# A change to a kernel

A Trainium2 kernel in raw Bass. Each change is traced through the code before it is run; then its result is given, and at the end why.

## The inputs

From the reference program:

~~~python
kernel_name = 'mk_adj_preln_d4_adj_r2_8a1602'
~~~

The reference program's inputs, by name, type and shape:

~~~text
x: float32 [64, 128, 256]
adj: float32 [128, 128]
L0_gnn_Wq: float32 [256, 256]
L0_gnn_Wk: float32 [256, 256]
L0_gnn_Wv: float32 [256, 256]
L1_gnn_Wq: float32 [256, 256]
L1_gnn_bq: float32 [256]
L1_gnn_Wk: float32 [256, 256]
L1_gnn_bk: float32 [256]
L1_gnn_Wv: float32 [256, 256]
L1_gnn_bv: float32 [256]
L1_gnn_Wo: float32 [256, 256]
L1_gnn_bo: float32 [256]
L2_gnn_W: float32 [256, 256]
L2_gnn_a: float32 [512, 1]
L2_gnn_beta: float32 [1]
L3_gnn_weight: float32 [256, 256]
L3_gnn_bias: float32 [256]
~~~

## The kernel

This version passes the check below.

~~~python
from contextlib import ExitStack
import concourse.bass as bass
from concourse import mybir
ALU = mybir.AluOpType
ACT = mybir.ActivationFunctionType
F32 = mybir.dt.float32
F32R = mybir.dt.float32r
AX_X = mybir.AxisListType.X
def four_layer_graph_kernel(nc, x, adj, L0_gnn_Wq, L0_gnn_Wk, L0_gnn_Wv,
                            L1_gnn_Wq, L1_gnn_bq, L1_gnn_Wk, L1_gnn_bk, L1_gnn_Wv, L1_gnn_bv,
                            L1_gnn_Wo, L1_gnn_bo, L2_gnn_W, L2_gnn_a, L2_gnn_beta,
                            L3_gnn_weight, L3_gnn_bias, out):
    B, N, D = x.shape
    P = 128
    GB = 4
    G = B // GB
    C = D // P
    GN = GB * N
    GD = GB * D
    H = 8
    HD = D // H
    R = P // HD
    PB = 2
    NP = B // PB
    EPS = 1e-05
    ALPHA = 0.2
    BIG = 1000000000.0
    TINY = 1e-30
    assert N == P and GN == 512 and C == 2 and R == 4
    ctx = ExitStack()
    with ctx:
        def sb(name, shape, dt=F32):
            return ctx.enter_context(nc.sbuf_tensor(name, shape, dt))
        def sem(name):
            return ctx.enter_context(nc.semaphore(name))
        ps = ctx.enter_context(nc.psum_tensor("ps", [P, 8, 512], F32))
        xs = sb("xs", [P, B * D])
        adj_n = sb("adj_n", [P, N])
        ident = sb("ident", [P, P])
        ones = sb("ones", [P, P])
        maskb = sb("maskb", [P, N])
        beta_i = sb("beta_i", [P, N])
        beta_c = sb("beta_c", [P, 1])
        deg = sb("deg", [P, 1])
        deg_pos = sb("deg_pos", [P, 1])
        deg_safe = sb("deg_safe", [P, 1])
        deg_pow = sb("deg_pow", [P, 1])
        dis = sb("dis", [P, 1])
        adj_s = sb("adj_s", [P, N])
        norm_adj_t = sb("norm_adj_t", [P, N])
        expo = sb("expo", [P, GB])
        eps_c = sb("eps_c", [P, GB])
        bo_row = sb("bo_row", [P, D])
        b3_row = sb("b3_row", [P, D])
        bq_c = sb("bq_c", [P, C])
        bqs_c = sb("bqs_c", [P, C])
        bk_c = sb("bk_c", [P, C])
        bv_c = sb("bv_c", [P, C])
        bv_rep = sb("bv_rep", [P, C, P])
        a_row = sb("a_row", [P, 2, D])
        wq0 = sb("wq0", [P, C, D])
        wk0 = sb("wk0", [P, C, D])
        wv0 = sb("wv0", [P, C, D])
        wstage = sb("wstage", [P, 4, C * D])
        w_o = sb("w_o", [P, C, D])
        w2x = sb("w2x", [P, C, D + 2])
        w2c = sb("w2c", [P, C, 2])
        w2junk = sb("w2junk", [P, D])
        w2rep = sb("w2rep", [P, C, P])
        m_hi, m_lo = sb("m_hi", [P, C, D], F32R), sb("m_lo", [P, C, D], F32R)
        v0_hi, v0_lo = sb("v0_hi", [P, C, D], F32R), sb("v0_lo", [P, C, D], F32R)
        q1_hi, q1_lo = sb("q1_hi", [P, C, D], F32R), sb("q1_lo", [P, C, D], F32R)
        k1_hi, k1_lo = sb("k1_hi", [P, C, D], F32R), sb("k1_lo", [P, C, D], F32R)
        v1_hi, v1_lo = sb("v1_hi", [P, C, D], F32R), sb("v1_lo", [P, C, D], F32R)
        o1_hi, o1_lo = sb("o1_hi", [P, C, D], F32R), sb("o1_lo", [P, C, D], F32R)
        w3_hi, w3_lo = sb("w3_hi", [P, C, D], F32R), sb("w3_lo", [P, C, D], F32R)
        w2_hi, w2_lo = sb("w2_hi", [P, C, D + 2], F32R), sb("w2_lo", [P, C, D + 2], F32R)
        s2_hi, s2_lo = sb("s2_hi", [P, C, P], F32R), sb("s2_lo", [P, C, P], F32R)
        st = sb("st", [P, GB, 6])
        st_seen = sb("st_seen", [P, 1])
        mv = sb("mv", [P, GB, 2])
        neg_mean = sb("neg_mean", [P, GB])
        veps = sb("veps", [P, GB])
        rstd = sb("rstd", [P, 2, GB])
        nmr = sb("nmr", [P, 2, GB])
        xn = sb("xn", [P, GB, D])
        h_t = sb("h_t", [P, C, GN])
        h_hi = sb("h_hi", [P, C, GN], F32R)
        h_lo = sb("h_lo", [P, C, GN], F32R)
        buf_a = sb("buf_a", [P, C, GN])
        buf_b = sb("buf_b", [P, C, GN])
        vals = sb("vals", [P, 2, GB, D])
        rel = sb("rel", [P, GN])
        rel2 = sb("rel2", [P, GN])
        nrm = sb("nrm", [P, GB])
        rnrm = sb("rnrm", [P, GB])
        sc = wstage[:].rearrange("p (b r) m -> p (b r m)", b=PB).rearrange(
            "p (b r f n) -> p b r f n", b=PB, r=R, f=C)
        mx = sb("mx", [P, PB, R * C])
        pr = sb("pr", [P, 2, PB, R, C, N])
        sums = sb("sums", [P, PB, R * C])
        rinv = sb("rinv", [P, PB, R * C])
        pr_t = sb("pr_t", [P, 2, R, N])
        o_hi = sb("o_hi", [P, C, PB * N], F32R)
        o_lo = sb("o_lo", [P, C, PB * N], F32R)
        s1 = sb("s1", [P, GB])
        e2 = sb("e2", [P, GB, N])
        p2 = sb("p2", [P, GB, N])
        p2_t = sb("p2_t", [P, GB, N])
        elu1 = [pr[:, 0, k].rearrange("p r f n -> p (r f n)") for k in range(2)]
        mx2 = sb("mx2", [P, GB])
        sum2 = sb("sum2", [P, GB])
        ri2 = sb("ri2", [P, GB])
        hn = [pr[:, 1, k].rearrange("p r f n -> p (r f n)").rearrange("p (b d) -> p b d", b=GB) for k in range(2)]
        a_hi = sb("a_hi", [P, 2, C, GN], F32R)
        a_lo = (h_hi, h_lo)
        v_hi, v_lo = [a_hi[:, k].rearrange("p c n -> p (c n)") for k in range(2)]
        rel_hi, rel_lo = [t[:].rearrange("p c n -> p (c n)") for t in (o_hi, o_lo)]
        A_BANK = (5, 2)
        sems = {}
        def S(name):
            if name not in sems:
                sems[name] = sem(name)
            return sems[name]
        w_in, w_in2, x_in, x_out = S("w_in"), S("w_in2"), S("x_in"), S("x_out")
        su_pool, su_dve, su_pe, su_hi, su_lo = S("su_pool"), S("su_dve"), S("su_pe"), S("su_hi"), S("su_lo")
        bn_done, stat_ready, veps_done = S("bn_done"), S("stat_ready"), S("veps_done")
        rstd_done, nmr_ready = S("rstd_done"), S("nmr_ready")
        xn_ready, turned, ht_ready, hi_ready, lo_ready = S("xn_ready"), S("turned"), S("ht_ready"), S("hi_ready"), S("lo_ready")
        def xg(g, b=0, nb=GB):
            return xs[:, bass.ds(g * GD + b * D, nb * D)]
        def bc(ap, reps):
            return ap.unsqueeze(1).broadcast_to([P, reps, N])
        def bcol(ap, cols):
            return ap.unsqueeze(2).broadcast_to([P, ap.shape[1], cols])
        def flat(ap):
            return ap.rearrange("p a n -> p (a n)")
        def f32(ap):
            return ap.bitcast(F32)
        def rows(w):
            return w.rearrange("(c p) f -> p c f", p=P)
        loads = [(wq0[:], rows(L0_gnn_Wq)), (wk0[:], rows(L0_gnn_Wk)), (wv0[:], rows(L0_gnn_Wv)), (adj_n[:], adj)]
        loads2 = [(t[:], v.rearrange("(c p) -> p c", p=P)) for t, v in
                  ((bq_c, L1_gnn_bq), (bk_c, L1_gnn_bk), (bv_c, L1_gnn_bv))]
        loads2 += [(t[:], v.partition_broadcast(P)) for t, v in
                   ((bo_row, L1_gnn_bo), (b3_row, L3_gnn_bias), (beta_c, L2_gnn_beta))]
        loads2 += [(w_o[:], rows(L1_gnn_Wo))]
        loads2 += [(wstage[:, i].rearrange("p (c f) -> p c f", c=C), rows(w))
                   for i, w in enumerate((L1_gnn_Wq, L1_gnn_Wk, L1_gnn_Wv, L3_gnn_weight))]
        loads2 += [(w2x[:, :, 0:D], rows(L2_gnn_W))]
        loads2 += [(a_row[:], L2_gnn_a.rearrange("(t f) o -> (o t) f", t=2).partition_broadcast(P))]
        staged = [(q1_hi, q1_lo), (k1_hi, k1_lo), (v1_hi, v1_lo), (w3_hi, w3_lo)]
        block = ctx.enter_context(nc.Block())
        @block.sync
        def _(sp):
            def load_x(g):
                sp.dma_start(xg(g).rearrange("p (b d) -> p b d", b=GB),
                             x[bass.ds(g * GB, GB)].rearrange("b n d -> n b d")).then_inc(x_in, 16)
            load_x(0)
            with nc.allow_non_contiguous_dma(reason="bias columns"):
                for dst, src in loads:
                    sp.dma_start(dst, src).then_inc(w_in, 16)
                sp.wait_ge(x_in, 16)
                load_x(1)
                for dst, src in loads2:
                    sp.dma_start(dst, src).then_inc(w_in2, 16)
            with sp.Fori(2, G) as g:
                sp.wait_ge(x_in, g * 16)
                load_x(g)
            with sp.Fori(0, G - 1) as g:
                sp.wait_ge(S("fin3"), g + 1)
                sp.dma_start(out[bass.ds(g * GB, GB)].rearrange("b n d -> n b d"),
                             xg(g).rearrange("p (b d) -> p b d", b=GB)).then_inc(x_out, 16)
            for i in range(2):
                sp.wait_ge(S("fin3"), G + i)
                sp.dma_start(out[bass.ds((G - 1) * GB + PB * i, PB)].rearrange("b n d -> n b d"),
                             xg(G - 1, PB * i, PB).rearrange("p (b d) -> p b d", b=PB)).then_inc(x_out, 16)
            sp.wait_ge(x_out, 16 * (G + 1))
        @block.tensor
        def _(pe):
            def proj_t(bank, w_hi, w_lo, part):
                h = h_hi if part == "hi" else h_lo
                for f in range(C):
                    for w in ((w_hi, w_lo) if part == "hi" else (w_hi,)):
                        for c in range(C):
                            m = pe.matmul(ps[:, bank + f, :], w[:, c, f * P:(f + 1) * P], h[:, c, :],
                                          start=(part == "hi" and w is w_hi and c == 0),
                                          stop=(part == "lo" and c == C - 1), skip_group_check=True)
                return m
            def proj_n(o, hs, cols, w_hi, w_lo):
                for i, (h, w) in enumerate(((hs[0], w_hi), (hs[0], w_lo), (hs[1], w_hi))):
                    for c in range(C):
                        m = pe.matmul(o, h[:, c, cols], w[:, c, :], start=(i == 0 and c == 0),
                                      stop=(i == 2 and c == C - 1), skip_group_check=True)
                return m
            def nodes(b):
                return slice(b * N, (b + 1) * N)
            def half_bank(bank, b):
                return ps[:, bank + b // 2, (b % 2) * D:(b % 2 + 1) * D]
            def turn(n, bank):
                pe.wait_ge(xn_ready, n + 1)
                for c in range(C):
                    for b in range(GB):
                        m = pe.transpose(ps[:, bank + c, nodes(b)], xn[:, b, c * P:(c + 1) * P], ident[:])
                m.then_inc(turned, 1)
            pe.wait_ge(su_pool, 1)
            pe.wait_ge(w_in, 16 * len(loads))
            for dc in range(C):
                for ec in range(C):
                    m = pe.matmul(ps[:, dc, 0:D], wq0[:, ec, dc * P:(dc + 1) * P], wk0[:, ec, :],
                                  start=(ec == 0), stop=(ec == C - 1))
            for dc in range(C):
                for ec in range(C):
                    m = pe.transpose(ps[:, 2 + dc, ec * P:(ec + 1) * P], wv0[:, ec, dc * P:(dc + 1) * P], ident[:])
            m.then_inc(su_pe, 1)
            turn(0, 5)
            pe.wait_ge(su_dve, 1)
            def l0(g, first):
                pe.wait_ge(hi_ready, g + 1)
                proj_t(0, m_hi, m_lo, "hi")
                pe.wait_ge(lo_ready, g + 1)
                proj_t(0, m_hi, m_lo, "lo").then_inc(S("g_done"), 1)
                if first:
                    pe.wait_ge(su_dve, 2)
                else:
                    pe.wait_ge(S("fin0"), g)
                v0(0)
                pe.wait_ge(S("gt_ready"), g + 1)
                for b in range(GB):
                    for c in range(C):
                        m = pe.matmul(ps[:, 4, nodes(b)], h_t[:, c, nodes(b)], buf_a[:, c, nodes(b)],
                                      start=(c == 0), stop=(c == C - 1))
                m.then_inc(S("rel_done"), 1)
                v0(1)
                turn(g + 1, 5)
                pe.wait_ge(S("rel_lo_ready"), g + 1)
                pe.wait_ge(S("v_lo_ready"), 2 * g + 1)
                apply_rel(0)
                pe.wait_ge(S("rel2_ready"), g + 1)
                for k in range(GB):
                    m = pe.matmul(ps[:, 7, k:k + 1], rel2[:, nodes(k)], ones[:, 0:1], start=True, stop=True)
                m.then_inc(S("nrm_done"), 1)
                pe.wait_ge(S("v_lo_ready"), 2 * g + 2)
                apply_rel(1).then_inc(S("out0_done"), 1)
            def v0(half):
                for b in (2 * half, 2 * half + 1):
                    m = proj_n(half_bank(2, b), (h_hi, h_lo), nodes(b), v0_hi, v0_lo)
                m.then_inc(S("v_done"), 1)
            def apply_rel(half):
                for b in (2 * half, 2 * half + 1):
                    cols = slice(b * D, (b + 1) * D)
                    for i, (r, v) in enumerate(((rel_hi, v_hi), (rel_hi, v_lo), (rel_lo, v_hi))):
                        m = pe.matmul(half_bank(2, b), r[:, nodes(b)], v[:, cols], start=(i == 0), stop=(i == 2),
                                      skip_group_check=True)
                return m
            l0(0, True)
            pe.wait_ge(S("nrm_ready"), 1)
            pe.wait_ge(su_dve, 3)
            pe.transpose(ps[:, 7, 0:N], adj_s[:], ident[:])
            for c in range(C):
                m = pe.matmul(ps[:, 7, D:2 * D], bv_rep[:, c, :], w_o[:, c, :], start=(c == 0), stop=(c == C - 1))
            m.then_inc(su_pe, 1)
            with pe.Fori(1, G) as g:
                l0(g, False)
            def project_qk(bank, w_hi, w_lo, name):
                for f in range(C):
                    cols = slice(f * P, (f + 1) * P)
                    for i, (w, h) in enumerate(((w_hi, h_hi), (w_lo, h_hi), (w_hi, h_lo))):
                        for c in range(C):
                            m = pe.matmul(ps[:, bank + f, :], w[:, c, cols], h[:, c, :], start=(i == 0 and c == 0),
                                          stop=(i == 2 and c == C - 1), skip_group_check=True)
                    m.then_inc(S(name), 1)
            def scores(g, half):
                if not half:
                    pe.wait_ge(S("q_ready"), C * g + C)
                    pe.wait_ge(S("k_ready"), C * g + 1)
                for b2 in range(PB):
                    for f in range(C):
                        for r in range(R):
                            if not half and b2 == 0 and f == 0 and r == 2 + C - 1:
                                pe.wait_ge(S("k_ready"), C * g + 2)
                            hd = slice(r * HD, (r + 1) * HD)
                            o = b2 * C * N + f * N
                            m = pe.matmul(ps[:, r, o:o + N], buf_a[hd, f, nodes(PB * half + b2)],
                                          buf_b[hd, f, nodes(PB * half + b2)], start=True, stop=True)
                m.then_inc(S("s_done"), 1)
            def attend(half, p, project):
                def turn_p(j):
                    b2, f = divmod(j, C)
                    pe.wait_ge(S("prob_ready"), 2 * p + b2 + 1)
                    if j >= 2:
                        pe.wait_ge(S("pt_ready"), 4 * p + j - 1)
                    for r in range(R):
                        m = pe.transpose(ps[:, 4 + f, nodes(r)], pr[:, half, b2, r, f, :], ident[:])
                    m.then_inc(S("pt_done"), 1)
                def apply_p(j):
                    b2, f = divmod(j, C)
                    pe.wait_ge(S("pt_ready"), 4 * p + j + 1)
                    if j == 0 and not (isinstance(p, int) and p == 0):
                        pe.wait_ge(S("o_lo_ready"), p)
                    o = f * PB * N + b2 * N
                    for r in range(R):
                        v_cols = slice(f * P + r * HD, f * P + (r + 1) * HD)
                        m = pe.matmul(ps[r * HD:(r + 1) * HD, 6, o:o + N], vals[:, 0, 2 * half + b2, v_cols],
                                      pr_t[:, j % 2, r, :], start=True, stop=True)
                    return m
                turn_p(0)
                turn_p(1)
                if project:
                    project_o(p - 1, 0)
                apply_p(0)
                turn_p(2)
                apply_p(1)
                turn_p(3)
                if project:
                    project_o(p - 1, 1)
                apply_p(2)
                apply_p(3).then_inc(S("pv_done"), 1)
            def project_o(p, b2):
                if b2 == 0:
                    pe.wait_ge(S("o_lo_ready"), p + 1)
                    if not (isinstance(p, int) and p == 0):
                        pe.wait_ge(S("fin1"), p)
                m = proj_n(half_bank(7, b2), (o_hi, o_lo), nodes(b2), o1_hi, o1_lo)
                if b2 == PB - 1:
                    m.then_inc(S("y_done"), 1)
            def v1():
                for b in range(GB):
                    m = proj_n(half_bank(4, b), (h_hi, h_lo), nodes(b), v1_hi, v1_lo)
                m.then_inc(S("v1_done"), 1)
            def l1(g, first):
                if not first:
                    pe.wait_ge(S("masked"), 4 * g)
                pe.wait_ge(hi_ready, g + G + 1)
                pe.wait_ge(lo_ready, g + G + 1)
                project_qk(0, q1_hi, q1_lo, "q_done")
                if first:
                    pe.wait_ge(S("fin0"), G)
                project_qk(2, k1_hi, k1_lo, "k_done")
                scores(g, 0)
                if not first:
                    attend(1, 2 * g - 1, True)
                if first:
                    v1()
                pe.wait_ge(S("masked"), 4 * g + 2)
                turn(g + G + 1, 0)
                if not first:
                    v1()
                pe.wait_ge(ht_ready, g + G + 2)
                scores(g, 1)
                pe.wait_ge(S("v1_ready"), g + 1)
                attend(0, 2 * g, not first)
            pe.wait_ge(su_lo, 1)
            l1(0, True)
            with pe.Fori(1, G) as g:
                l1(g, False)
            def sum_rows(g, first):
                pe.wait_ge(hi_ready, g + 2 * G + 1)
                if not first:
                    pe.wait_ge(S("e_ready"), g)
                for w in (s2_hi, s2_lo):
                    for c in range(C):
                        pe.matmul(ps[:, 4, :], w[:, c, :], h_hi[:, c, :], start=(w is s2_hi and c == 0), stop=False,
                                  skip_group_check=True)
                pe.wait_ge(lo_ready, g + 2 * G + 1)
                for c in range(C):
                    m = pe.matmul(ps[:, 4, :], s2_hi[:, c, :], h_lo[:, c, :], start=False, stop=(c == C - 1),
                                  skip_group_check=True)
                m.then_inc(S("s2_done"), 1)
            def project2(g, first, last):
                if not first:
                    pe.wait_ge(S("h_ready"), g)
                for b in (2, 3, 0, 1):
                    if b == 0 and not last:
                        turn(g + 2 * G + 1, 5)
                    if b == 0 and not (isinstance(g, int) and g < 2):
                        pe.wait_ge(S("ry_ready"), g - 1)
                    m = proj_n(ps[:, b, 0:D + 2], (h_hi, h_lo), nodes(b), w2_hi, w2_lo)
                m.then_inc(S("h_done"), 1)
            def turn_p2(g):
                pe.wait_ge(S("p2_ready"), g)
                for b in range(GB):
                    m = pe.transpose(ps[:, 7, nodes(b)], p2[:, b, :], ident[:])
                m.then_inc(S("p2_turned"), 1)
            def attend2(g, slot, last):
                pe.wait_ge(S("p2t_ready"), g)
                pe.wait_ge(S("h_ready"), g if last else g + 1)
                for b in range(GB):
                    m = pe.matmul(half_bank(0, b), p2_t[:, b, :], vals[:, slot, b, :], start=True, stop=True)
                m.then_inc(S("att_done"), 1)
            def l2(g, slot, first, last):
                sum_rows(g, first)
                project2(g, first, last)
                if not first:
                    turn_p2(g)
                    attend2(g, 1 - slot, False)
            pe.wait_ge(S("masked"), 2 * NP)
            pe.wait_ge(hi_ready, 2 * G + 1)
            pe.wait_ge(lo_ready, 2 * G + 1)
            project2(0, True, True)
            attend(1, NP - 1, True)
            sum_rows(0, True)
            for b2 in range(PB):
                project_o(NP - 1, b2)
            turn(2 * G + 1, 5)
            pe.wait_ge(S("fin1"), NP)
            l2(1, 0, False, False)
            with pe.Fori(0, (G - 4) // 2) as i:
                l2(2 * i + 2, 1, False, False)
                l2(2 * i + 3, 0, False, False)
            l2(G - 2, 1, False, False)
            l2(G - 1, 0, False, True)
            def gather(g, slot):
                pe.wait_ge(S("hn_ready"), g + 1)
                if not (isinstance(g, int) and g < 2):
                    pe.wait_ge(S("a_lo_ready"), g - 1)
                for b in range(GB):
                    for c in range(C):
                        m = pe.matmul(ps[:, A_BANK[slot] + c, nodes(b)], hn[slot][:, b, c * P:(c + 1) * P],
                                      norm_adj_t[:], start=True, stop=True)
                m.then_inc(S("a_done"), 1)
            def project3(g, slot, last=False):
                pe.wait_ge(S("a_lo_ready"), g + 1)
                if not (isinstance(g, int) and g == 0):
                    pe.wait_ge(S("fin3"), g)
                for b in range(GB):
                    m = proj_n(half_bank(0, b), (a_hi[:, slot], a_lo[slot]), nodes(b), w3_hi, w3_lo)
                    if b == GB - 1 or last and b == PB - 1:
                        m.then_inc(S("out3_done"), 1)
            gather(0, 0)
            pe.wait_ge(S("h_ready"), G)
            gather(1, 1)
            turn_p2(G)
            attend2(G, 0, True)
            pe.wait_ge(S("ry_ready"), G)
            project3(0, 0)
            with pe.Fori(0, (G - 2) // 2) as i:
                for k in range(2):
                    gather(2 * i + k + 2, k)
                    project3(2 * i + k + 1, 1 - k)
            project3(G - 1, 1, True)
        @block.vector
        def _(dve):
            def stats(n, g, ready, count):
                dve.wait_ge(ready, count)
                for b in range(GB):
                    i = dve.bn_stats(st[:, b, :], xg(g, b, 1))
                i.then_inc(bn_done, 1)
                if not (isinstance(n, int) and n == 0):
                    dve.wait_ge(nmr_ready, n)
                dve.wait_ge(bn_done, n + 1)
                dve.tensor_copy(st_seen[:], st[:, 0, 0:1])
                for b in range(GB):
                    i = dve.bn_aggr(mv[:, b, :], st[:, b, :])
                i.then_inc(S("mv_own"), 1)
                dve.wait_ge(S("mv_own"), n + 1)
                dve.tensor_scalar(neg_mean[:], mv[:, :, 0], -1.0, None, ALU.mult).then_inc(stat_ready, 1)
            def hi_part(n):
                dve.wait_ge(ht_ready, n + 1)
                dve.tensor_copy(h_hi[:], h_t[:]).then_inc(hi_ready, 1)
            def lo_part(n):
                dve.wait_ge(hi_ready, n + 1)
                dve.tensor_tensor(h_lo[:], h_t[:], f32(h_hi[:]), ALU.subtract).then_inc(lo_ready, 1)
            own = [0]
            def mine(i):
                own[0] += 1
                i.then_inc(S("su_own"), 1)
                dve.wait_ge(S("su_own"), own[0])
            def split(hi, lo, src):
                mine(dve.tensor_copy(hi, src))
                return dve.tensor_tensor(lo, src, f32(hi), ALU.subtract)
            stats(0, 0, x_in, 16)
            dve.wait_ge(w_in, 16 * len(loads))
            dve.tensor_reduce(deg[:], adj_n[:], AX_X, ALU.add).then_inc(S("deg_ready"), 1)
            dve.wait_ge(su_pe, 1)
            split(m_hi[:], m_lo[:], ps[:, 0:2, 0:D]).then_inc(su_dve, 1)
            hi_part(0)
            lo_part(0)
            split(v0_hi[:], v0_lo[:], ps[:, 2:4, 0:D]).then_inc(su_dve, 1)
            stats(1, 1, x_in, 32)
            dve.wait_ge(w_in2, 16 * len(loads2))
            dve.wait_ge(su_pool, 1)
            dve.tensor_scalar(maskb[:], adj_n[:], -1.0, BIG, ALU.add, ALU.mult)
            dve.tensor_scalar(beta_i[:], ident[:], beta_c[:, 0:1], None, ALU.mult)
            mine(dve.tensor_scalar(b3_row[:], b3_row[:], -1.0, None, ALU.add))
            dve.tensor_scalar(bqs_c[:], bq_c[:], float(HD) ** -0.5, None, ALU.mult)
            for c in range(C):
                dve.tensor_scalar(bv_rep[:, c, :], ones[:], bv_c[:, c:c + 1], None, ALU.mult)
            dve.wait_ge(S("dis_ready"), 1)
            mine(dve.tensor_scalar(deg_pos[:], deg[:], 0.0, None, ALU.is_gt))
            mine(dve.tensor_tensor(dis[:], deg_pow[:], deg_pos[:], ALU.mult))
            dve.tensor_scalar(adj_s[:], adj_n[:], dis[:, 0:1], None, ALU.mult).then_inc(su_dve, 1)
            def setup_adj():
                dve.wait_ge(su_pe, 2)
                dve.tensor_scalar(norm_adj_t[:], ps[:, 7, 0:N], dis[:, 0:1], None, ALU.mult)
                dve.tensor_tensor(bo_row[:], ps[:, 7, D:2 * D], bo_row[:], ALU.add).then_inc(su_dve, 1)
            def v_lo_part(g, half):
                cols = slice(2 * half * D, 2 * (half + 1) * D)
                dve.wait_ge(S("v_hi_ready"), 2 * g + half + 1)
                dve.tensor_tensor(v_lo[:, cols], ps[:, 2 + half, :], f32(v_hi[:, cols]), ALU.subtract)\
                   .then_inc(S("v_lo_ready"), 1)
            def l0(g, stats_args, between=None):
                if not between:
                    stats(g + 2, *stats_args)
                v_lo_part(g, 0)
                dve.wait_ge(S("rel_done"), g + 1)
                dve.tensor_tensor(rel[:].rearrange("p (b n) -> p b n", b=GB),
                                  ps[:, 4, :].rearrange("p (b n) -> p b n", b=GB),
                                  bc(adj_n[:], GB), ALU.mult).then_inc(S("rel_ready"), 1)
                dve.wait_ge(S("rel_hi_ready"), g + 1)
                dve.tensor_tensor(rel_lo, rel[:], f32(rel_hi), ALU.subtract).then_inc(S("rel_lo_ready"), 1)
                v_lo_part(g, 1)
                hi_part(g + 1)
                dve.wait_ge(S("nrm_done"), g + 1)
                dve.tensor_copy(nrm[:], ps[:, 7, 0:GB]).then_inc(S("nrm_ready"), 1)
                lo_part(g + 1)
                if between:
                    stats(g + 2, *stats_args)
                    between()
                dve.wait_ge(S("out0_done"), g + 1)
                dve.wait_ge(S("rnrm_ready"), g + 1)
                for b in range(GB):
                    i = dve.scalar_tensor_tensor(xg(g, b, 1), ps[:, 2 + b // 2, (b % 2) * D:(b % 2 + 1) * D],
                                                 rnrm[:, b:b + 1], xg(g, b, 1), ALU.mult, ALU.add)
                i.then_inc(S("fin0"), 1)
            l0(0, (2, x_in, 48), setup_adj)
            with dve.Fori(1, G - 2) as g:
                l0(g, (g + 2, x_in, g * 16 + 48))
            l0(G - 2, (0, S("fin0"), 1))
            l0(G - 1, (1, S("fin0"), 2))
            for c in range(C):
                for t in range(2):
                    mine(dve.tensor_tensor(w2junk[:], w2x[:, c, 0:D], a_row[:, t, :], ALU.mult))
                    mine(dve.tensor_reduce(w2c[:, c, t:t + 1], w2junk[:], AX_X, ALU.add))
            for c in range(C):
                dve.tensor_copy(w2x[:, c, D:D + 2], w2c[:, c, 0:1].broadcast_to([P, 2]))
                mine(dve.tensor_scalar(w2rep[:, c, :], ones[:], w2c[:, c, 1:2], None, ALU.mult))
            split(w2_hi[:], w2_lo[:], w2x[:])
            split(s2_hi[:], s2_lo[:], w2rep[:])
            def mask_max(g, half):
                p = 2 * g + half
                dve.wait_ge(S("s_done"), p + 1)
                for b2 in range(PB):
                    if not (isinstance(g, int) and p < 1):
                        dve.wait_ge(S("shifted"), 2 * p + b2 - 1)
                    dve.tensor_tensor(sc[:, b2], ps[:, 0:R, b2 * C * N:(b2 + 1) * C * N].rearrange(
                        "p r (f n) -> p r f n", f=C),
                        maskb[:].unsqueeze(1).unsqueeze(1).broadcast_to([P, R, C, N]), ALU.add)\
                       .then_inc(S("masked"), 1)
                    dve.wait_ge(S("masked"), 2 * p + b2 + 1)
                    dve.tensor_reduce(mx[:, b2, :], sc[:, b2].rearrange("p r f n -> p (r f) n"), AX_X,
                                      ALU.max).then_inc(S("max_ready"), 1)
            def sum_probs(p, half, b2):
                dve.wait_ge(S("exp_ready"), 2 * p + b2 + 1)
                dve.tensor_reduce(sums[:, b2], pr[:, half, b2].rearrange("p r f n -> p (r f) n"), AX_X, ALU.add)\
                   .then_inc(S("sums_own"), 1)
                dve.wait_ge(S("sums_own"), 2 * p + b2 + 1)
                if not (isinstance(p, int) and p == 0):
                    dve.wait_ge(S("prob_ready"), 2 * p + b2 - 1)
                dve.reciprocal(rinv[:, b2], sums[:, b2]).then_inc(S("rinv_ready"), 1)
            def o_lo_part(p):
                dve.wait_ge(S("o_hi_ready"), p + 1)
                dve.tensor_tensor(flat(o_lo[:]), ps[:, 6, :], f32(flat(o_hi[:])), ALU.subtract)\
                   .then_inc(S("o_lo_ready"), 1)
            def add1(g, half, p):
                dve.wait_ge(S("y_done"), p + 1)
                dve.wait_ge(S("bias1"), g + 1)
                dve.tensor_tensor(xg(g, PB * half, PB), ps[:, 7, :], xg(g, PB * half, PB), ALU.add)\
                   .then_inc(S("fin1"), 1)
            def l1(g, first, stats_args):
                mask_max(g, 0)
                if not first:
                    add1(g - 1, 0, 2 * g - 2)
                sum_probs(2 * g, 0, 0)
                if not first:
                    o_lo_part(2 * g - 1)
                sum_probs(2 * g, 0, 1)
                stats(g + G + 2, *stats_args)
                mask_max(g, 1)
                if not first:
                    add1(g - 1, 1, 2 * g - 1)
                sum_probs(2 * g + 1, 1, 0)
                o_lo_part(2 * g)
                sum_probs(2 * g + 1, 1, 1)
            l1(0, True, (2, S("fin0"), G))
            with dve.Fori(1, G - 2) as g:
                l1(g, False, (g + 2, S("fin0"), G))
            l1(G - 2, False, (0, S("fin1"), 2))
            l1(G - 1, False, (1, S("fin1"), 4))
            stats(2 * G + 2, 2, S("fin1"), 2 * 3)
            add1(G - 1, 0, NP - 2)
            o_lo_part(NP - 1)
            add1(G - 1, 1, NP - 1)
            def l2(g, slot, first, last, stats_args):
                dve.wait_ge(S("s2_done"), g + 1)
                dve.wait_ge(S("s1_ready"), g + 1)
                if not first:
                    dve.wait_ge(S("shifted2"), g)
                dve.tensor_tensor(e2[:], ps[:, 4, :].rearrange("p (b n) -> p b n", b=GB), bcol(s1[:], N),
                                  ALU.add).then_inc(S("e_ready"), 1)
                if not first:
                    p2t_part(g)
                dve.wait_ge(S("e_ready"), g + 1)
                dve.scalar_tensor_tensor(e2[:], e2[:], ALPHA, e2[:], ALU.mult, ALU.max).then_inc(S("lr_ready"), 1)
                if not last:
                    dve.wait_ge(hi_ready, g + 2 * G + 2)
                    dve.scalar_tensor_tensor(flat(h_lo[:]), flat(ps[:, 5:7, :]), 0.0, f32(flat(h_hi[:])), ALU.max,
                                             ALU.subtract).then_inc(lo_ready, 1)
                dve.wait_ge(S("masked2"), g + 1)
                dve.tensor_reduce(mx2[:], e2[:], AX_X, ALU.max).then_inc(S("max2_ready"), 1)
                stats(g + 2 * G + 3, *stats_args)
                dve.wait_ge(S("exp2_ready"), g + 1)
                dve.tensor_reduce(sum2[:], p2[:], AX_X, ALU.add).then_inc(S("sum2_own"), 1)
                dve.wait_ge(S("sum2_own"), g + 1)
                dve.reciprocal(ri2[:], sum2[:]).then_inc(S("ri2_ready"), 1)
                if not first:
                    elu_part(g, slot)
            def p2t_part(g):
                dve.wait_ge(S("p2_turned"), g)
                dve.tensor_tensor(p2_t[:], ps[:, 7, :].rearrange("p (b n) -> p b n", b=GB), bc(beta_i[:], GB),
                                  ALU.add).then_inc(S("p2t_ready"), 1)
            def elu_part(g, slot):
                dve.wait_ge(S("ry_ready"), g)
                if not (isinstance(g, int) and g < 3):
                    dve.wait_ge(S("fin2"), g - 2)
                dve.scalar_tensor_tensor(elu1[slot], flat(buf_b[:]), 1.0, flat(buf_a[:]), ALU.min, ALU.add)\
                   .then_inc(S("elu_ready"), 1)
            l2(0, 0, True, False, (3, S("fin1"), NP))
            l2(1, 1, False, False, (4, S("fin1"), NP))
            with dve.Fori(0, (G - 6) // 2) as i:
                for k in range(2):
                    l2(2 * i + k + 2, k, False, False, (2 * i + k + 5, S("fin1"), NP))
            l2(G - 4, 0, False, False, (G - 1, S("fin1"), NP))
            l2(G - 3, 1, False, False, (0, S("fin2"), 1))
            l2(G - 2, 0, False, False, (1, S("fin2"), 2))
            l2(G - 1, 1, False, True, (2, S("fin2"), 3))
            def lo3(g, slot):
                dve.wait_ge(S("a_hi_ready"), g + 1)
                dve.tensor_tensor(a_lo[slot][:], ps[:, A_BANK[slot]:A_BANK[slot] + C, :], f32(a_hi[:, slot]),
                                  ALU.subtract).then_inc(S("a_lo_ready"), 1)
            def add3(g):
                dve.wait_ge(S("out3_done"), g + 1)
                dve.wait_ge(S("bias3"), g + 1)
                dve.tensor_tensor(xg(g), flat(ps[:, 0:2, :]), xg(g), ALU.add).then_inc(S("fin3"), 1)
            def l3(g, slot, ahead):
                add3(g - 1)
                if ahead:
                    stats(g + 3 * G + 4, g + 4, S("fin2"), g + 5)
                lo3(g + 1, slot)
            lo3(0, 0)
            p2t_part(G)
            lo3(1, 1)
            stats(3 * G + 3, 3, S("fin2"), 4)
            elu_part(G, 0)
            stats(3 * G + 4, 4, S("fin2"), 5)
            with dve.Fori(0, (G - 6) // 2) as i:
                for k in range(2):
                    l3(2 * i + k + 1, k, True)
            for g in range(G - 5, G - 1):
                l3(g, (g + 1) % 2, g == G - 5)
            add3(G - 2)
            dve.wait_ge(S("bias3"), G)
            for i in range(2):
                dve.wait_ge(S("out3_done"), G + i)
                dve.tensor_tensor(xg(G - 1, PB * i, PB), ps[:, i, :], xg(G - 1, PB * i, PB), ALU.add)\
                   .then_inc(S("fin3"), 1)
        @block.scalar
        def _(act):
            def normalise(n, g):
                act.wait_ge(nmr_ready, n + 1)
                if not (isinstance(n, int) and n == 0):
                    act.wait_ge(turned, n)
                for b in range(GB):
                    i = act.activation(xn[:, b, :], xg(g, b, 1), ACT.Identity, bias=nmr[:, 0, b:b + 1],
                                       scale=rstd[:, 0, b:b + 1])
                i.then_inc(xn_ready, 1)
            def h_part(n, bank):
                act.wait_ge(turned, n + 1)
                act.activation(h_t[:], ps[:, bank:bank + 2, :], ACT.Relu).then_inc(ht_ready, 1)
            def hi_part(n):
                act.wait_ge(ht_ready, n + 1)
                act.activation(h_hi[:], h_t[:], ACT.Copy).then_inc(hi_ready, 1)
            normalise(0, 0)
            h_part(0, 5)
            def v_hi_part(g, half):
                act.wait_ge(S("v_done"), 2 * g + half + 1)
                act.activation(v_hi[:, 2 * half * D:2 * (half + 1) * D], ps[:, 2 + half, :], ACT.Copy)\
                   .then_inc(S("v_hi_ready"), 1)
            def l0(g, nxt):
                first = isinstance(g, int) and g == 0
                if not first:
                    normalise(g + 1, nxt)
                act.wait_ge(S("g_done"), g + 1)
                act.activation(buf_a[:], ps[:, 0:2, :], ACT.Copy).then_inc(S("gt_ready"), 1)
                v_hi_part(g, 0)
                if first:
                    normalise(g + 1, nxt)
                act.wait_ge(S("rel_ready"), g + 1)
                act.activation(rel_hi, rel[:], ACT.Copy).then_inc(S("rel_hi_ready"), 1)
                v_hi_part(g, 1)
                act.activation(rel2[:], rel[:], ACT.Square).then_inc(S("rel2_ready"), 1)
                h_part(g + 1, 5)
            l0(0, 1)
            act.wait_ge(w_in2, 16 * len(loads2))
            for i, (hi, lo) in enumerate(staged):
                act.activation(flat(hi[:]), wstage[:, i], ACT.Copy)
            act.activation(o1_hi[:], w_o[:], ACT.Copy).then_inc(su_hi, 1)
            with act.Fori(1, G - 1) as g:
                l0(g, g + 1)
            l0(G - 1, 0)
            def take_turned(p, j):
                act.wait_ge(S("pt_done"), 4 * p + j + 1)
                act.activation(flat(pr_t[:, j % 2]), ps[:, 4 + j % C, :], ACT.Copy).then_inc(S("pt_ready"), 1)
            def exponent(p, half, b2):
                act.wait_ge(S("shifted"), 2 * p + b2 + 1)
                t = pr[:, half, b2].rearrange("p r f n -> p (r f n)")
                act.activation(t, t, ACT.Exp).then_inc(S("exp_ready"), 1)
            def o_hi_part(p):
                act.wait_ge(S("pv_done"), p + 1)
                if not (isinstance(p, int) and p == 0):
                    act.wait_ge(S("y_done"), p)
                act.activation(flat(o_hi[:]), ps[:, 6, :], ACT.Copy).then_inc(S("o_hi_ready"), 1)
            def take_q(g, f):
                act.wait_ge(S("q_done"), C * g + f + 1)
                act.activation(buf_a[:, f, :], ps[:, f, :], ACT.Identity, bias=bqs_c[:, f:f + 1],
                               scale=float(HD) ** -0.5).then_inc(S("q_ready"), 1)
            def l1(g, first, nxt):
                take_q(g, 1)
                for f in range(C):
                    act.wait_ge(S("k_done"), C * g + f + 1)
                    act.activation(buf_b[:, f, :], ps[:, 2 + f, :], ACT.Identity, bias=bk_c[:, f:f + 1])\
                       .then_inc(S("k_ready"), 1)
                normalise(g + G + 1, nxt)
                if not first:
                    for j in range(PB * C):
                        take_turned(2 * g - 1, j)
                if first:
                    h_part(g + G + 1, 0)
                exponent(2 * g, 0, 0)
                if not first:
                    o_hi_part(2 * g - 1)
                    h_part(g + G + 1, 0)
                exponent(2 * g, 0, 1)
                act.wait_ge(S("v1_done"), g + 1)
                act.activation(flat(vals[:, 0]), flat(ps[:, 4:6, :]), ACT.Copy).then_inc(S("v1_ready"), 1)
                hi_part(g + G + 1)
                for j in range(PB * C):
                    take_turned(2 * g, j)
                exponent(2 * g + 1, 1, 0)
                o_hi_part(2 * g)
                if not (isinstance(g, int) and g == G - 1):
                    take_q(g + 1, 0)
                exponent(2 * g + 1, 1, 1)
            act.wait_ge(su_dve, 3)
            take_q(0, 0)
            l1(0, True, 1)
            with act.Fori(1, G - 1) as g:
                l1(g, False, g + 1)
            l1(G - 1, False, 0)
            def natural(g, slot):
                act.wait_ge(nmr_ready, g + 3 * G + 1)
                if not (isinstance(g, int) and g < 2):
                    act.wait_ge(S("a_done"), g - 1)
                for b in range(GB):
                    i = act.activation(hn[slot][:, b, :], xg(g, b, 1), ACT.Relu, bias=nmr[:, slot, b:b + 1],
                                       scale=rstd[:, slot, b:b + 1])
                i.then_inc(S("hn_ready"), 1)
            def output2(g, first):
                act.wait_ge(S("att_done"), g)
                if not first:
                    act.wait_ge(S("elu_ready"), g - 1)
                act.activation(buf_b[:], ps[:, 0:2, :], ACT.Exp).then_inc(S("ey_done"), 1)
                act.activation(buf_a[:], ps[:, 0:2, :], ACT.Relu).then_inc(S("ry_ready"), 1)
            def take_h(g, slot, first):
                act.wait_ge(S("h_done"), g + 1)
                if not first:
                    act.wait_ge(S("e_ready"), g)
                act.activation(s1[:], ps[:, 0:GB, D], ACT.Copy).then_inc(S("s1_ready"), 1)
                act.activation(vals[:, slot], ps[:, 0:GB, 0:D], ACT.Copy).then_inc(S("h_ready"), 1)
            def l2(g, slot, last, nxt):
                if not (isinstance(g, int) and g == 0):
                    take_h(g, slot, False)
                if not last:
                    act.wait_ge(turned, g + 2 * G + 2)
                    act.activation(h_hi[:], ps[:, 5:7, :], ACT.Relu).then_inc(hi_ready, 1)
                if nxt is not None:
                    normalise(g + 2 * G + 2, nxt)
                if last:
                    natural(1, 1)
                if not (isinstance(g, int) and g == 0):
                    output2(g, isinstance(g, int) and g == 1)
                act.wait_ge(S("shifted2"), g + 1)
                act.activation(p2[:], p2[:], ACT.Exp).then_inc(S("exp2_ready"), 1)
            take_h(0, 1, True)
            for j in range(PB * C):
                take_turned(NP - 1, j)
            o_hi_part(NP - 1)
            normalise(2 * G + 1, 1)
            l2(0, 1, False, 2)
            l2(1, 0, False, 3)
            with act.Fori(0, (G - 4) // 2) as i:
                l2(2 * i + 2, 1, False, 2 * i + 4)
                l2(2 * i + 3, 0, False, 2 * i + 5)
            l2(G - 2, 1, False, None)
            natural(0, 0)
            l2(G - 1, 0, True, None)
            def hi3(g, slot):
                act.wait_ge(S("a_done"), g + 1)
                act.activation(a_hi[:, slot], ps[:, A_BANK[slot]:A_BANK[slot] + C, :], ACT.Copy)\
                   .then_inc(S("a_hi_ready"), 1)
            hi3(0, 0)
            hi3(1, 1)
            output2(G, False)
            natural(2, 0)
            with act.Fori(0, (G - 4) // 2) as i:
                for k in range(2):
                    natural(2 * i + k + 3, 1 - k)
                    hi3(2 * i + k + 2, k)
            natural(G - 1, 1)
            hi3(G - 2, 0)
            hi3(G - 1, 1)
        @block.gpsimd
        def _(pool):
            def rstd_part(n, last_used, count, slot=0):
                pool.wait_ge(stat_ready, n + 1)
                pool.tensor_tensor(veps[:], mv[:, :, 1], eps_c[:], ALU.add).then_inc(veps_done, 1)
                if last_used is not None:
                    pool.wait_ge(last_used, count)
                pool.wait_ge(veps_done, n + 1)
                pool.tensor_tensor(rstd[:, slot], veps[:], expo[:], ALU.pow).then_inc(rstd_done, 1)
                pool.wait_ge(rstd_done, n + 1)
                pool.tensor_tensor(nmr[:, slot], neg_mean[:], rstd[:, slot], ALU.mult).then_inc(nmr_ready, 1)
            def lo_part(n):
                pool.wait_ge(hi_ready, n + 1)
                pool.tensor_tensor(h_lo[:], h_t[:], f32(h_hi[:]), ALU.subtract).then_inc(lo_ready, 1)
            def add_row(g, row, name):
                v = xg(g).rearrange("p (b d) -> p b d", b=GB)
                pool.tensor_tensor(v, v, row[:].unsqueeze(1).broadcast_to([P, GB, D]), ALU.add).then_inc(S(name), 1)
            pool.memset(expo[:], -0.5)
            pool.memset(eps_c[:], EPS)
            pool.memset(ones[:], 1.0)
            pool.memset(ident[:], 0.0).then_inc(S("su_zero"), 1)
            pool.wait_ge(S("su_zero"), 1)
            pool.affine_select(out=ident[:], in_=ident[:], compare_op=ALU.not_equal, fill=1.0, base=0,
                               pattern=[[-1, P]], channel_multiplier=1).then_inc(su_pool, 1)
            pool.wait_ge(su_pool, 1)
            rstd_part(0, None, 0)
            pool.wait_ge(S("deg_ready"), 1)
            pool.tensor_scalar(deg_safe[:], deg[:], TINY, None, ALU.max).then_inc(S("dis_own"), 1)
            rstd_part(1, xn_ready, 1)
            pool.wait_ge(S("dis_own"), 1)
            pool.tensor_tensor(deg_pow[:], deg_safe[:], expo[:, 0:1], ALU.pow).then_inc(S("dis_ready"), 1)
            def l0(g):
                rstd_part(g + 2, xn_ready, g + 2)
                pool.wait_ge(S("nrm_ready"), g + 1)
                pool.tensor_tensor(rnrm[:], nrm[:], expo[:], ALU.pow).then_inc(S("rnrm_ready"), 1)
            l0(0)
            pool.wait_ge(su_hi, 1)
            for i, (hi, lo) in enumerate(staged):
                pool.tensor_tensor(flat(lo[:]), wstage[:, i], f32(flat(hi[:])), ALU.subtract)
            pool.tensor_tensor(o1_lo[:], w_o[:], f32(o1_hi[:]), ALU.subtract).then_inc(su_lo, 1)
            with pool.Fori(1, G) as g:
                l0(g)
            def shift_scores(g, half, b2):
                p = 2 * g + half
                pool.wait_ge(S("max_ready"), 2 * p + b2 + 1)
                if not (isinstance(g, int) and p < 2):
                    pool.wait_ge(S("pt_done"), 4 * p - 4)
                pool.tensor_tensor(pr[:, half, b2].rearrange("p r f n -> p (r f) n"),
                                   sc[:, b2].rearrange("p r f n -> p (r f) n"), bcol(mx[:, b2, :], N),
                                   ALU.subtract).then_inc(S("shifted"), 1)
            def scale_probs(p, half, b2):
                pool.wait_ge(S("rinv_ready"), 2 * p + b2 + 1)
                t = pr[:, half, b2].rearrange("p r f n -> p (r f) n")
                pool.tensor_tensor(t, t, bcol(rinv[:, b2, :], N), ALU.mult).then_inc(S("prob_ready"), 1)
            def l1(g):
                for half in range(2):
                    for b2 in range(PB):
                        shift_scores(g, half, b2)
                    last = isinstance(g, int) and g == G - 1
                    if half and not last:
                        rstd_part(g + G + 2, xn_ready, g + G + 2)
                    for b2 in range(PB):
                        scale_probs(2 * g + half, half, b2)
                    if half and last:
                        rstd_part(g + G + 2, xn_ready, g + G + 2)
                    if not half:
                        lo_part(g + G + 1)
                pool.wait_ge(S("fin0"), g + 1)
                add_row(g, bo_row, "bias1")
            pool.wait_ge(su_dve, 4)
            l1(0)
            with pool.Fori(1, G - 1) as g:
                l1(g)
            l1(G - 1)
            def add2(g, slot):
                pool.wait_ge(S("elu_ready"), g)
                pool.tensor_tensor(xg(g - 1), elu1[slot], xg(g - 1), ALU.add).then_inc(S("fin2"), 1)
            def scale2(g):
                pool.wait_ge(S("ri2_ready"), g + 1)
                pool.tensor_tensor(p2[:], p2[:], bcol(ri2[:], N), ALU.mult).then_inc(S("p2_ready"), 1)
            def l2(g, slot):
                pool.wait_ge(S("lr_ready"), g + 1)
                pool.tensor_tensor(e2[:], e2[:], bc(adj_n[:], GB), ALU.mult).then_inc(S("masked2"), 1)
                pool.wait_ge(S("max2_ready"), g + 1)
                if not (isinstance(g, int) and g == 0):
                    pool.wait_ge(S("p2_turned"), g)
                pool.tensor_tensor(p2[:], e2[:], bcol(mx2[:], N), ALU.subtract).then_inc(S("shifted2"), 1)
                if not (isinstance(g, int) and g < 2):
                    add2(g - 1, 1 - slot)
                scale2(g)
                if not (isinstance(g, int) and g > G - 3):
                    rstd_part(g + 2 * G + 3, xn_ready, g + 2 * G + 3)
            rstd_part(2 * G + 2, xn_ready, 2 * G + 2)
            l2(0, 0)
            l2(1, 1)
            with pool.Fori(0, (G - 4) // 2) as i:
                for k in range(2):
                    l2(2 * i + k + 2, k)
            l2(G - 2, 0)
            rstd_part(3 * G + 1, None, 0, 1)
            l2(G - 1, 1)
            rstd_part(3 * G + 2, S("hn_ready"), 1, 0)
            add2(G - 1, 1)
            add_row(0, b3_row, "bias3")
            rstd_part(3 * G + 3, S("hn_ready"), 2, 1)
            add2(G, 0)
            add_row(1, b3_row, "bias3")
            with pool.Fori(0, (G - 4) // 2) as i:
                for k in range(2):
                    rstd_part(2 * i + k + 3 * G + 4, S("hn_ready"), 2 * i + k + 3, k)
                    add_row(2 * i + k + 2, b3_row, "bias3")
            pool.wait_ge(S("hn_ready"), G)
            add_row(G - 2, b3_row, "bias3")
            add_row(G - 1, b3_row, "bias3")
_INS = ['x', 'adj', 'L0_gnn_Wq', 'L0_gnn_Wk', 'L0_gnn_Wv', 'L1_gnn_Wq', 'L1_gnn_bq', 'L1_gnn_Wk', 'L1_gnn_bk',
        'L1_gnn_Wv', 'L1_gnn_bv', 'L1_gnn_Wo', 'L1_gnn_bo', 'L2_gnn_W', 'L2_gnn_a', 'L2_gnn_beta',
        'L3_gnn_weight', 'L3_gnn_bias']
_OUTS = [((64, 128, 256), 'float32')]
def kernel(**inputs):
    import numpy as _np
    import concourse.bacc as _bacc
    from concourse import mybir as _mybir
    from concourse.bass_utils import run_bass_kernel_spmd as _run
    nc = _bacc.Bacc("TRN2", target_bir_lowering=False, num_devices=1)
    arrays, args = {}, []
    for name in _INS:
        a = _np.ascontiguousarray(inputs[name])
        arrays[f"in_{name}_dram"] = a
        args.append(nc.dram_tensor(f"in_{name}_dram", a.shape, _mybir.dt.from_np(a.dtype), kind="ExternalInput").ap())
    for i, (shape, dtype) in enumerate(_OUTS):
        dt = _mybir.dt.from_np(_np.dtype(dtype))
        args.append(nc.dram_tensor(f"out_{i}_dram", shape, dt, kind="ExternalOutput").ap())
    four_layer_graph_kernel(nc, *args)
    r = _run(nc, [arrays], core_ids=[0])
    got = tuple(r.results[0][f"out_{i}_dram"] for i in range(len(_OUTS)))
    return got[0]
~~~

## The check

Each version is built for the chip and then run in the instruction-level simulator with its race detector on. The run must end, and the outputs must be finite and agree with the reference within bounds. A version can fail by a data race, a semaphore race, a deadlock, NaN or inf, wrong values, a read of memory that it has not written, or a refusal by the build. The simulator fills memory that was never written with NaN and refuses most reads of bytes that still belong to an earlier tile.

## Change 1, to the kernel above

~~~diff
--- before.py
+++ after.py
@@ -515,7 +515,6 @@
                 dve.tensor_copy(nrm[:], ps[:, 7, 0:GB]).then_inc(S("nrm_ready"), 1)
                 lo_part(g + 1)
                 if between:
-                    stats(g + 2, *stats_args)
                     between()
                 dve.wait_ge(S("out0_done"), g + 1)
                 dve.wait_ge(S("rnrm_ready"), g + 1)
@@ -523,6 +522,8 @@
                     i = dve.scalar_tensor_tensor(xg(g, b, 1), ps[:, 2 + b // 2, (b % 2) * D:(b % 2 + 1) * D],
                                                  rnrm[:, b:b + 1], xg(g, b, 1), ALU.mult, ALU.add)
                 i.then_inc(S("fin0"), 1)
+                if between:
+                    stats(g + 2, *stats_args)
             l0(0, (2, x_in, 48), setup_adj)
             with dve.Fori(1, G - 2) as g:
                 l0(g, (g + 2, x_in, g * 16 + 48))
@@ -851,9 +852,13 @@
             pool.wait_ge(S("dis_own"), 1)
             pool.tensor_tensor(deg_pow[:], deg_safe[:], expo[:, 0:1], ALU.pow).then_inc(S("dis_ready"), 1)
             def l0(g):
-                rstd_part(g + 2, xn_ready, g + 2)
+                first = isinstance(g, int)
+                if not first:
+                    rstd_part(g + 2, xn_ready, g + 2)
                 pool.wait_ge(S("nrm_ready"), g + 1)
                 pool.tensor_tensor(rnrm[:], nrm[:], expo[:], ALU.pow).then_inc(S("rnrm_ready"), 1)
+                if first:
+                    rstd_part(g + 2, xn_ready, g + 2)
             l0(0)
             pool.wait_ge(su_hi, 1)
             for i, (hi, lo) in enumerate(staged):
~~~

### Trace

1. The hunks.
 - DVE `l0`, removal: under `if between:` the call `stats(g + 2, *stats_args)` leaves its place before `between()`. Buffers `st`, `st_seen`, `mv`, `neg_mean`, reads of `xs`; semaphores `x_in`, `bn_done`, `nmr_ready`, `mv_own`, `stat_ready`.
 - DVE `l0`, addition: the same call now follows the four `scalar_tensor_tensor` and the `fin0` increment. Only g=0 has `between=setup_adj`.
 - Pool `l0`: for a Python int g (only `l0(0)`), `rstd_part(2, xn_ready, 2)` moves behind the `rnrm` pow. Buffers `veps`, `rstd`, `nmr`, `nrm`, `rnrm`. The Fori body keeps its order.

2. Do the two reorderings meet in a cycle? DVE for g=0 now runs: `nrm_ready`→1, `lo_part(1)`, `setup_adj`, wait `out0_done` 1, wait `rnrm_ready` 1, add, `fin0`→1, then stats(2) giving `stat_ready`→3. Pool after `dis_ready`: wait `nrm_ready` 1, pow, `rnrm_ready`→1, then `rstd_part(2)` waiting `stat_ready` 3. `rnrm_ready` no longer stands behind `stat_ready` 3, so the DVE wait before stats(2) can be met. Had only DVE moved, pool would have held `rnrm_ready` behind stats(2); the pool hunk removes that cycle.

3. Does PE reach `out0_done` 1 and `su_pe` 2 without stats(2)? PE `l0(0)` needs `hi_ready` 1, `lo_ready` 1, `su_dve` 2, `gt_ready` 1, `xn_ready` 2 in `turn(1, 5)`, `rel_lo_ready` 1, `v_lo_ready` 1 and 2, `rel2_ready` 1. `xn_ready` 2 is from ACT `normalise(1, 1)`, waiting `nmr_ready` 2, produced by pool `rstd_part(1)` from stats(1), all earlier. For `su_pe` 2 PE waits `nrm_ready` 1 and `su_dve` 3; DVE gave both before `setup_adj`. ACT `h_part(1)` needs `turned` 2 only, so `hi_part(1)` runs. No term needs `stat_ready` 3.

4. After g=0: stats(2) waits `x_in` 48 (SP issues load 2 once `x_in` is 32, with no compute wait) and `nmr_ready` 2 (met). Pool `rstd_part(2)` waits `xn_ready` 2, met, and gives `nmr_ready` 3. DVE Fori g=1 runs stats(3) at `x_in` 64 and waits `nmr_ready` 3: pool issues that before its `su_hi` wait. ACT Fori g=1 starts with `normalise(2)`, needing `nmr_ready` 3; its earlier staged copies need only `w_in2`. PE g=1 waits `fin0` 1, already given. A middle trip g=7 has the old order: stats(9) then `rnrm` for 7. Last trip G-1=15 likewise. Closed.

5. Is `st` overwritten under a reader? Stats(2) writes `st` after stats(1) waited `mv_own` 2; stats(3) follows `mv_own` 3. `mv` and `neg_mean` for n=2 are written after `dve.wait_ge(nmr_ready, n)` with n=2, which follows pool's reads for n=1. For n=3 the wait is 3, after the moved `rstd_part(2)`. The `bn_done` 3 wait orders `st` before `bn_aggr`. Closed.

6. Are `rstd`/`nmr` for n=2 written while ACT reads n=1? `pool.wait_ge(last_used, count)` is `xn_ready` 2, after the last activation of `normalise(1)`. `veps` for n=2 follows pool's `rstd_done` 2 wait, which covers its previous read. Closed.

7. Does pow read `nrm` safely when earlier? It waits `nrm_ready` 1, attached to the copy. `expo` was written by a pool memset before the `su_zero` and `su_pool` waits, and `rstd_part(0)` and `(1)` have since used it. The g=1 rewrite of `nrm` comes after DVE waited `rnrm_ready` 1. The g=1 rewrite of `rnrm` waits `nrm_ready` 2, whose copy follows the g=0 adds on DVE. Closed.

8. Did stats(2) shield `setup_adj`? It reads bank 7 after `su_pe` 2, and `dis` was completed through `mine`. PE's next bank-7 write, the g=1 norm matmuls, follows `fin0` 1, which stands behind both `setup_adj` instructions; this order is kept. The `nrm` copy from bank 7 is done before PE's transpose, by `nrm_ready` 1. Closed.

9. Does the g=0 add clash with earlier readers of group 0? `normalise(0)` precedes `xn_ready` 1, then `turned`, then `out0_done` 1. Stats(2) reads group 2, which the add does not touch. Banks 2 and 3 are freed by `fin0` 1 as before. The later `stats(G, 0, fin0, 1)` counts are unchanged, since each semaphore gets the same number of increments.

10. Weighing: no cycle, unguarded overwrite or changed arithmetic was found. The riskiest new access is the early `rnrm` pow reading `nrm`, closed by `pool.wait_ge(S("nrm_ready"), g + 1)`; the riskiest wait is DVE's `rnrm_ready` 1 before stats(2), closed by pool now issuing the pow first. The forecast is a pass.

Verdict before the run: it passes the check (chance of passing: 95 in 100).

### Result

The version passed the check.

## Why change 1 passed

A near version deadlocked:

~~~text
DeadlockException: Deadlock detected!
simulate(): machine quiescent with 49 timeline(s) still parked — deadlock:
  core 0 I-1384: parked on SemWait { wait: SyncWait { sync_type: semaphore, id: 166, ant_name: Some("rnrm_ready"), wait_mode: sem_ge_imm, wait_value: Some(1), wait_reg: None }, receive_overhead_ns: 7 }
  core 0 I-249: parked on SemWait { wait: SyncWait { sync_type: semaphore, id: 130, ant_name: Some("fin0"), wait_mode: sem_ge_reg, wait_value: None, wait_reg: Some("PE_PE___fori_227_i_snap_230") }, receive_overhead_ns: 29 }
[cut]
~~~

From that version to this one:

~~~diff
--- before.py
+++ after.py
@@ -853,7 +853,11 @@
             pool.tensor_tensor(deg_pow[:], deg_safe[:], expo[:, 0:1], ALU.pow).then_inc(S("dis_ready"), 1)
             def l0(g):
-                rstd_part(g + 2, xn_ready, g + 2)
+                first = isinstance(g, int)
+                if not first:
+                    rstd_part(g + 2, xn_ready, g + 2)
                 pool.wait_ge(S("nrm_ready"), g + 1)
                 pool.tensor_tensor(rnrm[:], nrm[:], expo[:], ALU.pow).then_inc(S("rnrm_ready"), 1)
+                if first:
+                    rstd_part(g + 2, xn_ready, g + 2)
             l0(0)
             pool.wait_ge(su_hi, 1)
~~~

The easiest place to break is the handshake between DVE and Pool at g=0. DVE now waits `dve.wait_ge(S("rnrm_ready"), g + 1)` before it issues `stats(2)`, the only source of `stat_ready` 3. Pool's `rstd_part(2)` begins with `pool.wait_ge(stat_ready, n + 1)`, which is that same 3. This version issues the `rnrm` pow first, after `nrm_ready` 1, and only then calls `rstd_part` under `if first:`. So `rnrm_ready` 1 no longer depends on `stat_ready` 3.

The near version kept `rstd_part(g + 2, xn_ready, g + 2)` ahead of the pow. Its message shows a wait parked on `rnrm_ready` with value 1, which matches DVE's wait at g=0, and a PE loop wait parked on `fin0`, likely `pe.wait_ge(S("fin0"), g)`. The excerpt prints no Pool wait; that it stood at `stat_ready` 3 follows from the code.

The rule comes from the code: each engine's stream reaches its waits in written order, so an increment placed behind an unmet wait cannot meet the other engine's wait. The Fori trips are safe because there DVE still runs stats before its `rnrm_ready` wait. Reuse of `rstd` and `nmr` stays guarded by `xn_ready` 2, and that of `mv` and `neg_mean` by `nmr_ready` 2. A chip run is not run.

The trace in hindsight. The forecast was right. Step 2 decided it: it found that moving only the DVE call would leave `rnrm_ready` behind `stat_ready` 3, which is the near version's deadlock, and that the Pool edit removes it. Steps 3 and 4 rightly cleared PE and ACT of any need for `stat_ready` 3 before `fin0` 1, and recount correctly: `x_in` 48 and 64, `nmr_ready` 3 for `normalise(2)`. The reuse guards in steps 5 to 8 also hold. The passing run settles the doubt about a remaining cycle or race in the simulator.

To carry over. When a producer call is moved behind a wait on one engine, check whether the engine that supplies that wait first waits for the moved call's increment, and trace Python-unrolled trips apart from the Fori trips.
